# A change to a kernel

A Trainium2 kernel in raw Bass. Each change is traced through the code before it is run; then its result is given, and at the end why.

## The inputs

From the reference program:

~~~python
kernel_name = 'mk_flamingo_gated_d1_seqx_r4_3ae2ac'
~~~

The reference program's inputs, by name, type and shape:

~~~text
x: float32 [8, 512, 256]
ctx_1024: float32 [8, 512, 256]
g_xattn: float32 [1]
g_ffn: float32 [1]
L0_xattn_Wq: float32 [256, 256]
L0_xattn_bq: float32 [256]
L0_xattn_Wk: float32 [256, 256]
L0_xattn_bk: float32 [256]
L0_xattn_Wv: float32 [256, 256]
L0_xattn_bv: float32 [256]
L0_xattn_Wo: float32 [256, 256]
L0_xattn_bo: float32 [256]
L0_ffn_clip_x: float32 [1]
L0_ffn_clip_down: float32 [1]
L0_ffn_w_gate: float32 [704, 256]
L0_ffn_w_up: float32 [704, 256]
L0_ffn_w_down: float32 [256, 704]
~~~

## The kernel

This version passes the check below. Parts that the changes do not touch are left out, as marked.

~~~python
from contextlib import ExitStack
import concourse.bass as bass
from concourse import mybir
F32 = mybir.dt.float32
BF16 = mybir.dt.bfloat16
I16 = mybir.dt.int16
ALU = mybir.AluOpType
ACT = mybir.ActivationFunctionType
AX = mybir.AxisListType
RMAX = bass.bass_isa.ReduceOp.max
P = 128
B, S, D, H = 8, 512, 256, 16
DK = D // H
NC = S // P
DC = D // P
CT = B * P
BANK = 512
I = 704
IC = (I + P - 1) // P
IL = I - (IC - 1) * P
EPS = 1e-5
# ... lines 22 to 36 stand in the diff
        sp.dma_start(tile[at:at + n * DK], k_stack[kc, h, first * DK:(first + n) * DK, :]).then_inc(loaded, 16)
        at += n * DK
def copy_queries(sp, q_stack, what, q_copied):
    c, dst, src = what
    done = q_copied[c]
    rows = q_stack[c].rearrange("h (r d) x -> h r (d x)", d=DK)
    sp.dma_start(rows[:, slice(*dst), :], rows[:, slice(*src), :]).then_inc(done, 16)
def bcast_rows(vec, n):
    return vec.rearrange("(a n) -> a n", a=1).to_broadcast([P, n])
# ... lines 46 to 51 left out
    for _ in range(count):
        nc.tensor.matmul(out, weights, moving, start=True, stop=True)
class Chain:
    def __init__(self, eng, sem):
        self.eng, self.sem, self.n = eng, sem, 0
    def __call__(self, ins):
        self.n += 1
        ins.then_inc(self.sem, 1)
        self.eng.wait_ge(self.sem, self.n)
KRING = 4
PARTS = 3
NT = NC * B
TB = 4
GB = 3
HALF = P // 2
# ... lines 67 to 69 left out
def load_couple(sp, p, k_stack, q_stack, mixed, odd, both, loaded):
    def rows(tile, stack, h, plan, chunks=NC):
        at = 0
# ... lines 73 to 82 left out
def prepare(nc, sem, x, ctx_in, wq, bq, wk, bk, wv, bv, wg, wu, wd, k_stack, q_stack, keep):
    wT, wd_T, w_scale, wd_row = keep["wT"], keep["wd_T"], keep["w_scale"], keep["wd_row"]
    stacked, vpad, xb, cb, drow, drq = (keep[n] for n in ("stacked", "vpad", "xb", "cb", "drow", "drq"))
    x_v = x.rearrange("b (c p) d -> c p b d", p=P)
    c_v = ctx_in.rearrange("b (c p) d -> c p b d", p=P)
    UB, PSLOTS = 3, 4
    with ExitStack() as es:
        def sb(name, shape, dt=F32):
            return es.enter_context(nc.sbuf_tensor(name, shape, dt))
# ... lines 92 to 103 left out
        parts = sb("parts", [P, GB, 3, CT], BF16)
# ... lines 105 to 122 left out
        s = {n: sem(n) for n in (
# ... lines 124 to 127 left out
        x_loaded = [sem(f"x_loaded{i}") for i in range(2)]
        c_loaded = [sem(f"c_loaded{i}") for i in range(2)]
        TR = 2 * DC * 2
        UN = 8
        GROUPS = 2 * DC
        EARLY_TURNS = 2
        START = ((), (4,), (5,), (6, 7), (8, 9), (10, 11), (12, 13), (14, 15))
        def group(c, g):
            return (g // DC, g % DC) if c == 0 else (g % 2, g // 2)
# ... lines 137 to 153 left out
        def normalised(c, i):
            return c + 1 if i == (1 if c else 3) and c + 1 < NC else None
        def v_turn(c, i):
# ... lines 157 to 165 stand in the diff
                def load_ctx(c):
                    sp.dma_start(cb[:, c % 2], c_v[c]).then_inc(c_loaded[c % 2], 16)
                def load_x(c):
# ... lines 169 to 173 left out
                for dst, src in ((bk_s, bk), (bq_s, bq)):
                    for dc in range(DC):
                        sp.dma_start(dst[:, dc:dc + 1], src[dc * P:(dc + 1) * P].rearrange("(h d o) -> d h o", d=DK, o=1),
                                     allow_slow_non_contiguous=True).then_inc(s["b_loaded"], 16)
                sp.dma_start(wv_s[:], wv.rearrange("(c p) n -> p c n", p=P)).then_inc(s["v_w_loaded"], 16)
                sp.dma_start(bv_s[:], bcast_rows(bv, D)).then_inc(s["v_w_loaded"], 16)
# ... lines 180 to 188 left out
                for c in range(NC):
# ... lines 190 to 193 left out
                    for g in range(GROUPS):
                        m, dc = group(c, g)
                        u = c * GROUPS + g
                        if u == NC * GROUPS - 1:
                            for i, count in written_before(u - 1):
                                sp.wait_ge(stacked[i], count)
                            sp.wait_ge(s["transposed"], TR * NC)
                            load_couple(sp, 0, k_stack, q_stack, keep["k_first"], keep["k_odd_first"],
# ... lines 202 to 214 stand in the diff
                add_identity(pool, ident[:], 1.0, s["id_f"])
                add_identity(pool, ident_b[:], 1.0, s["id_b"])
                add_identity(pool, keep["minus"][:], -1.0, s["minus_set"])
                for u in range(NC * UN):
                    g, n = u // 2, u % 2
                    col = slice(n * BANK, (n + 1) * BANK)
                    pool.wait_ge(s["part2_ready"], u + 1)
                    nc.gpsimd.tensor_tensor(parts[:, g % GB, 2, col], rest[:, u % UB, :], parts[:, g % GB, 1, col],
# ... lines 223 to 225 left out
                pool.memset(keep["k_first"][HALF:P, NC - 1, :], 0.0).then_inc(s["k_zeroed"], 1)
                pool.memset(keep["k_odd_first"][0:HALF], 0.0).then_inc(s["k_zeroed"], 1)
# ... lines 228 to 231 left out
            def _(pe):
# ... lines 233 to 327 left out
            def _(act):
# ... lines 329 to 331 left out
                def copy_ctx(k):
# ... lines 333 to 337 left out
                    nc.scalar.activation(cT[:, c % 2, w // 2, (w % 2) * BANK:(w % 2 + 1) * BANK],
                                         psT[:, k % 2, :], ACT.Copy).then_inc(s["c_copied"], 1)
                def store_weights(t):
                    act.wait_ge(s["w_turned"], t + 1)
                    if t < 2 * IC:
                        nc.scalar.activation(
                            wT[:, t // IC, :, (t % IC) * P:(t % IC + 1) * P],
                            psT[:, t % 2, :].bitcast(BF16)[:, 0:2 * P].rearrange("p (c n) -> p c n", n=P),
                            ACT.Copy).then_inc(s["w_stored"], 1)
                    else:
                        nc.scalar.activation(wd_T[:, t - 2 * IC, :], psT[:, t % 2, :].bitcast(BF16)[:, 0:D],
                                             ACT.Copy).then_inc(s["w_stored"], 1)
                def second_part(u):
                    g, n = u // 2, u % 2
                    act.wait_ge(s["rest_ready"], u + 1)
                    nc.scalar.activation(parts[:, g % GB, 1, n * BANK:(n + 1) * BANK], rest[:, u % UB, :],
                                         ACT.Copy).then_inc(s["part2_ready"], 1)
                act.wait_ge(s["ones_set"], 1)
                nc.scalar.activation(warm[:], ones[:, 0:B], ACT.Sqrt).then_inc(s["warmed"], 1)
                def permute(w_p, w_s, loaded, signs):
                    act.wait_ge(s[loaded], 16)
                    step = len(signs)
                    for j, value in enumerate(signs):
                        last = nc.scalar.activation(
                            w_p[:].rearrange("p c (e d h) -> p (c e) d h", e=DC, d=DK)[:, :, :, j::step],
                            w_s[:].rearrange("p c (e h d) -> p (c e) d h", e=DC, d=DK)[:, :, :, j::step],
                            ACT.Copy, scale=value)
# ... lines 365 to 371 left out
                for c in range(NC):
                    for i in range(UN):
                        (m, dc), n = group(c, i // 2), i % 2
                        u = c * UN + i
                        g = u // 2
# ... lines 377 to 383 stand in the diff
                            second_part(u - 1)
                        if c == 0 and i == 1:
                            permute(wq_p, wq_s, "wq_loaded", (1.0,))
# ... lines 387 to 398 left out
                nc.scalar.activation(wd_row[:], psT[:, 0, 0:D], ACT.Copy).then_inc(s["w_stored"], 1)
            @block.vector
            def _(dve):
# ... lines 402 to 485 left out
                nc.vector.tensor_scalar(bk_s[:], bk_s[:], sign[:, 1:2], None, ALU.mult).then_inc(s["bias_signed"], 1)
# ... lines 487 to 514 left out
def maxima(nc, sem, k_stack, q_stack, keep):
    lowest, minus = keep["lowest"], keep["minus"]
    RING = 2
    MIXED = NC - 1
    COUPLES = H // 2
    GROUPS = COUPLES * B
    with ExitStack() as es:
        def head_tile(name):
            return es.enter_context(nc.sbuf_tensor(name, [P, NC, CT], BF16))
# ... lines 524 to 528 left out
        last = es.enter_context(nc.sbuf_tensor("last", [P, 2, 2, S], BF16))
# ... lines 530 to 534 left out
        loaded = [keep["first_loaded"], sem("couple_loaded1")]
        x_scored, c_scored, y_scored, gained, c_copied, y_merged, c_merged, tiles_zeroed, folded = (
            sem("max_" + n) for n in ("x_scored", "c_scored", "y_scored", "gained", "c_copied", "y_merged", "c_merged",
                                      "tiles_zeroed", "folded"))
        with nc.Block() as block:
            @block.sync
            def _(sp):
                for p in range(COUPLES):
                    if p >= 2:
                        sp.wait_ge(y_scored, MIXED * B * (p - 1))
                    if p:
                        load_couple(sp, p, k_stack, q_stack, k_mixed[p % 2], k_odd[p % 2], q_pair[p % 2], loaded[p % 2])
                    first = sum(COPIES_OF_COUPLE[:p])
                    for what in QUERY_COPIES[first:first + COPIES_OF_COUPLE[p]]:
# ... lines 549 to 554 stand in the diff
                for h in range(H):
                    if h < KRING:
                        load_keys(sp, k_stack, 0, h, keep["ks"][:, h, :], keep["k_loaded"][h])
                    sp.dma_start(keep["qs"][:, h, :], q_stack[0, h]).then_inc(keep["q_loaded"][h], 16)
            @block.tensor
            def _(pe):
# ... lines 561 to 596 left out
            def _(pool):
                pool.memset(k_mixed[1][HALF:P, MIXED, :], 0.0).then_inc(tiles_zeroed, 1)
                pool.memset(k_odd[1][0:HALF], 0.0).then_inc(tiles_zeroed, 1)
            @block.scalar
            def _(act):
                for g in range(GROUPS):
# ... lines 603 to 612 left out
                    nc.scalar.activation(dst, ps_c[:], ACT.Copy).then_inc(c_copied, 1)
                nc.scalar.activation(spare[:], keep["zero_w"][:, 0:1], ACT.Exp)
            @block.vector
            def _(dve):
# ... lines 617 to 640 left out
                nc.vector.scalar_tensor_tensor(out=lowest[:, MIXED, :], in0=folds[:, 0, :], scalar=-1.0, in1=folds[:, 1, :],
                                               op0=ALU.mult, op1=ALU.min).then_inc(folded, 1)
def store_sums(sp, rows_out, out_s, stored, some=range(B)):
    for b in some:
        rows = slice(32 * (b % (B // 2)), 32 * (b % (B // 2) + 1))
        sp.dma_start(rows_out[:, :, b, :].rearrange("a (r p) q -> p (a r) q", p=32),
                     out_s[rows, :].rearrange("p (r b q) -> p r b q", b=2, q=P)[:, :, b // (B // 2), :]).then_inc(stored, 16)
def attend(nc, sem, k_stack, q_stack, out_parts, ffn_small, x_first, x_rest, keep):
# ... lines 649 to 653 left out
    PAIRS = H // 2
    CHUNK = NC * PAIRS
    ALL_PAIRS = NC * CHUNK
    LAG = 11
    RING = 12
    BLOCKS = 2 * B
# ... lines 660 to 662 left out
    BANK_HEADS = H // BANKS
    STORE_AT = 26
    BANK_PAIRS = BANK_HEADS // 2
# ... lines 666 to 677 stand in the diff
            if len(group) == 2 and p % RING == RING - 1:
                yield p, 1
                yield p + 1, 1
            else:
                yield p, len(group)
    def groups_before(r):
        return sum(len(list(groups(i))) for i in range(r))
    FIRST_PRESET = 4 * LAG + 4
    def preset(n):
        return n % 4 == 0 and FIRST_PRESET <= n < 4 * ALL_PAIRS
    def shift_at(qc, kc):
        return keep["lowest"][:, kc, bass.ds(qc * P, P)].rearrange("p (a q) -> p a q", a=1)
    with ExitStack() as es:
        def sb(name, shape, dt=F32):
            return es.enter_context(nc.sbuf_tensor(name, shape, dt))
        e = sb("e", [P, RING, QP, BLOCKS, 2])
        partial = sb("partial", [P, QP, len(GROUPS) + 1, 2])
        summed = sb("summed", [P, P])
# ... lines 696 to 700 left out
        (scored, exped, sum_done, recip_ready, recip_copied, pool_scaled, dve_scaled, multiplied,
         gathered, shift_set, bo_loaded, bo_split) = (sem(n) for n in ("scored", "exped", "sum_done", "recip_ready",
# ... lines 703 to 708 left out
        with nc.Block() as block:
            @block.sync
            def _(sp):
# ... lines 712 to 739 left out
                sp.dma_start(out_s[:, 0:D], bcast_rows(bo, D)).then_inc(bo_loaded, 16)
# ... lines 741 to 747 left out
                sp.wait_ge(scored, 2 * (ALL - H + 12))
                for m in range(DC):
                    load_sums(2, m)
                sp.wait_ge(multiplied, ALL_PAIRS - 2 * PAIRS)
# ... lines 752 to 756 left out
            def _(pe):
                def scores(qc, i, half):
# ... lines 759 to 770 left out
                    else:
                        nc.tensor.matmul(bank[:], (plus, minus)[h % 2][:], shift_at(qc, kc).to_broadcast([P, HB, P]),
                                         start=True, stop=False, skip_group_check=True)
                    for j in range(HB):
                        b = half * HB + j
                        last = nc.tensor.matmul(bank[:, j * P:(j + 1) * P], ks[:, i % KRING, b * P:(b + 1) * P],
                                                qs[:, h, b * P:(b + 1) * P], start=False, stop=j == HB - 1,
# ... lines 778 to 785 stand in the diff
                            col = (pair % BANK_PAIRS * 2 + b // HB) * P
                            grp = 32 * (b % HB)
                            v_col = pair * 3 * DK + DK * odd
# ... lines 789 to 793 left out
                def clear(j):
                    nc.tensor.matmul(acc[j][:], plus[:],
                                     zero_w[:, 0:1].to_broadcast([P, BANK]), start=True, stop=False,
# ... lines 797 to 814 left out
                pe.wait_ge(exped, 4 * ALL_PAIRS)
                pe.wait_ge(keep["o_loaded"][0], 16 * DC)
                for n, p in enumerate(range(ALL_PAIRS - LAG, ALL_PAIRS)):
# ... lines 818 to 824 stand in the diff
                def gather(qc, j):
                    act.wait_ge(multiplied, (qc + 1) * CHUNK - PAIRS + BANK_PAIRS * (j + 1))
                    part = slice(j * BANK, (j + 1) * BANK)
                    nc.scalar.activation(out_s[:, part], acc[j][:], ACT.Copy).then_inc(gathered, 1)
                def chunk(qc, first):
                    for j in range(CHUNK):
# ... lines 831 to 833 left out
                        for half in range(4):
                            n = 4 * p + half
                            act.wait_ge(scored, n + 1)
                            nc.scalar.activation(
                                e_at(p, half * HB, (half + 1) * HB).rearrange("p q z i -> p z q i"),
                                ps[n % SCORES][:].rearrange("p (z q i) -> p z q i", z=HB, i=2),
                                ACT.Exp, scale=(DK ** -0.5, -DK ** -0.5)[half // 2]).then_inc(exped, 1)
                            if preset(n + SCORES - 1):
                                act.wait_ge(exped, n)
                                nc.scalar.activation(ps[(n - 1) % SCORES][:].rearrange("p (b q) -> p b q", q=P),
                                                     shift_at((p + 1) // CHUNK, (p + 1) % CHUNK // PAIRS).to_broadcast([P, HB, P]),
                                                     ACT.Copy).then_inc(shift_set, 1)
# ... lines 846 to 859 left out
            def _(pool):
                def split_bias():
                    step = Chain(pool, bo_split)
                    left, parts = out_s[:, 0:D], keep["bo_parts"]
                    mid, low = slice(32, 64), slice(64, 96)
                    pool.wait_ge(bo_loaded, 16)
                    step(nc.gpsimd.tensor_copy(parts[:], left[0:96]))
                    nc.gpsimd.tensor_tensor(left[mid], left[mid], parts[mid], ALU.subtract)
                    step(nc.gpsimd.tensor_tensor(left[low], left[low], parts[low], ALU.subtract))
                    nc.gpsimd.tensor_copy(parts[mid], left[mid])
                    step(nc.gpsimd.tensor_copy(parts[low], left[low]))
                    step(nc.gpsimd.tensor_tensor(left[low], left[low], parts[low], ALU.subtract))
                    step(nc.gpsimd.tensor_copy(parts[low], left[low]))
                pool.memset(keep["ones_w"][:], 1.0 / 32).then_inc(keep["ones_set"], 1)
                split_bias()
                for p in range(ALL_PAIRS):
                    r = p // PAIRS
# ... lines 877 to 882 stand in the diff
            @block.vector
            def _(dve):
                def scale(p):
                    r = p // PAIRS
# ... lines 887 to 892 stand in the diff
                def add_up(p, n, k):
                    dve.wait_ge(exped, 4 * (p + n))
                    t = p % RING
                    nc.vector.tensor_reduce(partial[:, :, k, :], e[:, t:t + n].rearrange("p t q z i -> p q i t z"),
                                            AX.XY, ALU.add).then_inc(sum_done, 1)
                def invert(r, n):
                    done = groups_before(r + 1) + r
                    dve.wait_ge(sum_done, done)
                    nc.vector.tensor_reduce(summed[:].rearrange("p (q i) -> p q i", i=2),
                                            partial[:, :, 0:n, :].rearrange("p q k i -> p q i k"), AX.X, ALU.add
# ... lines 903 to 909 stand in the diff
                                          ).then_inc(recip_copied, 1)
                for r in range(NC * NC):
                    for k, (p, n) in enumerate(groups(r)):
                        if r:
                            if k == 0:
                                dve.wait_ge(sum_done, groups_before(r) + r)
                            if p % PAIRS < PAIRS - 1:
                                for i in range(n):
                                    scale(p + i - PAIRS)
                                if p % PAIRS + n == PAIRS - 1:
                                    scale(p + n - PAIRS)
# ... lines 921 to 935 left out
def ffn(nc, sem, x, out_parts, out, keep):
    wd_T, w_scale, wd_row = keep["wd_T"], keep["w_scale"], keep["wd_row"]
    gates, oT, hs = keep["gates"], keep["oT"], keep["hs"]
    o_v = out.rearrange("b (c p) d -> c p b d", p=P)
    NB = NT // TB
    PAIRS = B // 2
    PAIR_ITEMS = 2 * IC - 1
    ITEMS = NB // 2 * PAIR_ITEMS
# ... lines 944 to 952 left out
    with ExitStack() as es:
        def sb(name, shape, dt=F32):
            return es.enter_context(nc.sbuf_tensor(name, shape, dt))
# ... lines 956 to 958 left out
        tanh_g = sb("tanh_g", [P, 2])
        clip = sb("clip", [P, 2])
        x2 = sb("x2", [P, NT, D])
        xn = sb("xn", [P, NT, D])
# ... lines 963 to 965 left out
        h_scale = sb("h_scale", [P, 3])
        hmax = sb("hmax", [P, NB // 2 * PAIR_ITEMS // 2])
        gscale = sb("gscale", [P, 2 * IC])
        row = sb("row", [P, D])
        s = {n: sem("f_" + n) for n in (
# ... lines 971 to 975 left out
        written = sem("f_written")
# ... lines 977 to 985 left out
        with keep["projecting"] as e1:
            def sb1(name, shape, dt=F32):
                return e1.enter_context(nc.sbuf_tensor(name, shape, dt))
# ... lines 989 to 998 left out
            with nc.Block() as block:
                @block.sync
                def _(sp):
# ... lines 1002 to 1008 left out
                def _(pool):
                    add_identity(pool, ident_f[:], 1.0, s["id_f"])
                    for n in range(NT // 2):
# ... lines 1012 to 1018 left out
                        nc.gpsimd.tensor_tensor(x2[:, t, :], xn[:, t, :], given, ALU.add).then_inc(s["x2_ready"], 1)
# ... lines 1020 to 1022 left out
                def _(pe):
# ... lines 1024 to 1039 left out
                def _(act):
                    act.wait_ge(keep["small_loaded"], 16 * 5)
                    nc.scalar.activation(tanh_g[:], gates[:, 0:2], ACT.Tanh).then_inc(s["tanh_ready"], 1)
                    nc.scalar.activation(minus_exp[:], gates[:, 2:4], ACT.Exp, scale=-1.0).then_inc(s["exp_ready"], 1)
                    act.wait_ge(s["tanh_ready"], 1)
                    def scaled(n):
                        act.wait_ge(keep["y_ready"], n + 1)
                        nc.scalar.activation(xn[:, 2 * n:2 * n + 2, :],
                                             psY[:, n % SLOTS, :].rearrange("p (a d) -> p a d", a=2), ACT.Copy,
                                             scale=tanh_g[:, 0:1]).then_inc(s["y_scaled"], 1)
# ... lines 1050 to 1072 left out
                def _(dve):
# ... lines 1074 to 1085 left out
                    def scale_and_shift(c):
# ... lines 1087 to 1095 left out
                        nc.vector.scalar_tensor_tensor(out=nbias[:, t], in0=mv[:, t, 0], scalar=-1.0, in1=newton[:, t],
                                                       op0=ALU.mult, op1=ALU.mult).then_inc(s["shift_ready"], 1)
# ... lines 1098 to 1127 left out
                    step(nc.vector.tensor_scalar(gscale[:], w_scale[:, 0:2 * IC], x_scale[:, 1:2], None, ALU.mult))
        GB, UB, SB = 2, 4, 6
        POOL_I = (1, 3, 5, 7, 9)
        with ExitStack() as e2:
            xi = e2.enter_context(nc.sbuf_tensor("xi", [P, 2, DC, BANK], I16))
            xqT = e2.enter_context(nc.sbuf_tensor("xqT", [P, 2, DC, BANK], BF16))
            sil = e2.enter_context(nc.sbuf_tensor("sil", [P, SB, BANK], F32))
            up = e2.enter_context(nc.sbuf_tensor("up", [P, 2, BANK], F32))
            ones_row = e2.enter_context(nc.sbuf_tensor("ones_row", [1, P], F32))
            top = e2.enter_context(nc.sbuf_tensor("top", [1, 1], F32))
            psG = e2.enter_context(nc.psum_tensor("psG", [P, GB, BANK], F32))
# ... lines 1139 to 1145 stand in the diff
            def wait_product(eng, k):
                dve_n, pool_n = counts(k + 1)
                eng.wait_ge(s["h_dve"], dve_n)
                if pool_n:
                    eng.wait_ge(s["h_pool"], pool_n)
            def wait_up(pe, k):
                if by_pool(k):
# ... lines 1153 to 1155 left out
            with nc.Block() as block:
                @block.scalar
                def _(act):
# ... lines 1159 to 1168 left out
                    for n in range(NB):
                        for i, k in enumerate(items_of(n)):
# ... lines 1171 to 1174 left out
                            nc.scalar.activation(sil[:, k % SB, :], psG[:, k % GB, :], ACT.Silu,
                                                 scale=gscale[:, j:j + 1]).then_inc(s["sil_ready"], 1)
                            if by_pool(k):
# ... lines 1178 to 1180 left out
                                nc.scalar.activation(up[:, m % 2, :], psU[:, k % UB, :], ACT.Copy,
                                                     scale=gscale[:, IC + j:IC + j + 1]).then_inc(s["u_ready"], 1)
# ... lines 1183 to 1197 left out
                def _(dve):
# ... lines 1199 to 1204 left out
                    def part_max(part):
                        wait_product(dve, 2 * part + 1)
# ... lines 1207 to 1210 left out
                    for n in range(NB):
                        for i, k in enumerate(items_of(n)):
                            j = tile_of(k)
                            if not by_pool(k):
                                dve.wait_ge(s["sil_ready"], k + 1)
                                nc.vector.scalar_tensor_tensor(
                                    out=hs[:, k, :], in0=psU[:, k % UB, :],
                                    scalar=gscale[:, IC + j:IC + j + 1], in1=sil[:, k % SB, :],
                                    op0=ALU.mult, op1=ALU.mult).then_inc(s["h_dve"], 1)
                            if i == (2 if n else 4) and n + 1 < NB:
# ... lines 1221 to 1223 left out
                    step(part_max(ITEMS // 2 - 1))
                    nc.vector.tensor_reduce(amax[:, 2:3], hmax[:], AX.X, ALU.max).then_inc(s["hmax_ready"], 1)
                    dve.wait_ge(s["hmax_turned"], 1)
                    nc.vector.tensor_reduce(top[:], turned_max[0:1, 0:P], AX.X, ALU.max).then_inc(s["top_ready"], 1)
                    dve.wait_ge(s["hmax_all"], 1)
# ... lines 1229 to 1235 stand in the diff
                    for k in range(ITEMS):
                        if by_pool(k):
                            m = counts(k)[1]
                            pool.wait_ge(s["u_ready"], m + 1)
                            nc.gpsimd.tensor_tensor(hs[:, k, :], up[:, m % 2, :], sil[:, k % SB, :],
                                                    ALU.mult).then_inc(s["h_pool"], 1)
                @block.tensor
                def _(pe):
                    spin(nc, 4, psG[:, 1, :], wT[:, 0, 0, 0:P], wT[:, 0, 0, 0:BANK])
                    for n in range(NB):
                        pe.wait_ge(s["xqT_ready"], n + 1)
                        for i, k in enumerate(items_of(n)):
# ... lines 1248 to 1258 left out
                            if k >= GB:
                                pe.wait_ge(s["sil_ready"], k - GB + 1)
                            for w, dst, slot in ((0, psG, k % GB), (1, psU, k % UB)):
                                if w == 1 and k >= UB:
                                    wait_up(pe, k - UB)
                                for half in range(2 if j == IC - 1 else 1):
                                    rows = slice(half * IL, (half + 1) * IL) if j == IC - 1 else slice(0, P)
# ... lines 1266 to 1270 left out
                    pe.wait_ge(s["rounded"], DC * NB)
# ... lines 1272 to 1280 left out
        with ExitStack() as e3:
            RING = 2 * PAIR_ITEMS
            hq = e3.enter_context(nc.sbuf_tensor("hq", [P, RING, BANK], BF16))
            hi = e3.enter_context(nc.sbuf_tensor("hi", [P, PAIR_ITEMS, BANK], I16))
            def halves(n):
                a, z = readers_end(n - 1) if n else 0, readers_end(n)
# ... lines 1287 to 1299 stand in the diff
                @block.vector
                def _(dve):
                    def clipped(a, z, conversions):
                        dve.wait_ge(s["h_rounded"], conversions)
# ... lines 1304 to 1366 stand in the diff
    with ExitStack() as ctx:
        def sem(name):
            return ctx.enter_context(nc.semaphore(name))
        def sb(name, shape, dt):
            return ctx.enter_context(nc.sbuf_tensor(name, shape, dt))
        V_LEN = (H // 2) * 3 * DK
        sizes = (("qs", H * CT // 2), ("vpad", NC * B * V_LEN), ("ks", KRING * CT // 2), ("out_s", 4 * BANK))
        arena = sb("arena", [P, NT // TB * IC * BANK], F32)
        at, piece = 0, {}
        for name, size in sizes:
            piece[name] = arena[:, at:at + size]
            at += size
        assert at <= NT // TB * IC * BANK
        tokens = piece["qs"].rearrange("p (m i b d) -> p m i b d", m=2, i=2, d=D)
        keep = {
            "wd_T": sb("wd_T", [P, IC, D], BF16),
            "w_scale": sb("w_scale", [P, 2 * IC + DC], F32),
            "wd_row": sb("wd_row", [P, D], F32),
# ... lines 1385 to 1388 left out
            "ones_set": sem("ones_w_set"),
            "y_ready": sem("y_ready"),
# ... lines 1391 to 1402 left out
            "k_loaded": [sem(f"k_loaded{i}") for i in range(KRING)],
            "q_loaded": [sem(f"q_loaded{h}") for h in range(H)],
            "o_loaded": [sem(f"o_loaded{c}") for c in range(NC)],
            "small_loaded": sem("small_loaded"),
            "wT_dram": keep_wT,
            "x_rest": piece["vpad"][:, 0:(NC - 1) * B * D].rearrange("p (c b d) -> p c b d", c=NC - 1, d=D),
            "x_first": piece["ks"].rearrange("p (b d) -> p b d", d=D),
            "x_loaded": [sem(f"x_again{c}") for c in range(NC)],
            "stored": sem("stored"),
        }
        with ExitStack() as att:
            keep["lowest"] = att.enter_context(nc.sbuf_tensor("lowest", [P, NC, S], BF16))
            keep["plus"] = att.enter_context(nc.sbuf_tensor("plus", [P, P], BF16))
            keep["minus"] = att.enter_context(nc.sbuf_tensor("minus", [P, P], BF16))
# ... lines 1417 to 1422 stand in the diff
            keep["wT"] = turned_weights.enter_context(nc.sbuf_tensor("wT", [P, 2, DC, IC * P], BF16))
            prepare(nc, sem, x, ctx_in, wq, bq, wk, bk, wv, bv, wg, wu, wd, k_stack, q_stack, keep)
            maxima(nc, sem, k_stack, q_stack, keep)
            turned_weights.close()
            keep["turning"], keep["projecting"] = ExitStack(), ExitStack()
            keep["psX"] = keep["turning"].enter_context(nc.psum_tensor("psX", [P, DC, BANK], F32))
            keep["psY"] = keep["projecting"].enter_context(nc.psum_tensor("psY", [P, SCORES + 2, BANK], F32))
            attend(nc, sem, k_stack, q_stack, out_parts, (wo, bo, g_x, g_f, clip_x, clip_d),
                   x[:, 0:P, :].rearrange("b p d -> p b d"), x[:, P:S, :].rearrange("b (c p) d -> c p b d", p=P), keep)
        ffn(nc, sem, x, out_parts, out, keep)
# ... lines 1433 to 1450 left out
~~~

## The check

Each version is built for the chip and then run in the instruction-level simulator with its race detector on. The run must end, and the outputs must be finite and agree with the reference within bounds. A version can fail by a data race, a semaphore race, a deadlock, NaN or inf, wrong values, a read of memory that it has not written, or a refusal by the build. The simulator fills memory that was never written with NaN and refuses most reads of bytes that still belong to an earlier tile. The race detector takes semaphore waits and drains, with what follows from them, as order. Queue order serves between TensorE's matmuls and transposes, except in the row-tile case below; on another engine it does not order a compute instruction's write after an earlier compute instruction's read, whatever the distance. It also counts as data races, when nothing orders them, two engines on one PSUM bank and 32-partition quadrant, reads included; two matmuls from different row tiles of one tiling mode into one bank and quadrant; and two Pool instructions in which different Q7 cores both read or both write the same 16 partitions, the cores being counted from each operand's start partition. A wait on an engine's compute instruction covers its earlier compute instructions. Most reads of SBUF or PSUM bytes last written under another tensor's name are refused, padding included.

## Change 1, to the kernel above

~~~diff
--- before.py
+++ after.py
@@ -22,15 +22,18 @@
 QMAX = 127.0
 MAGIC = 12582912.0
 LOWEST = -3.0e38
-K_WRITTEN = (0, 1, 2)
+K_WRITTEN = (0, 1, 2, 3, 4)
+K_AT_LAST = (0, 1, 2)
 Q_WRITTEN = (0, 3, 6)
-WRITES = len(K_WRITTEN)
-K_READ = ((0, 3), (0, 3), (0, 2))
+K_READ = ((0, 4), (1, 4))
 Q_COPIED = (((1, 8, 3), (0, 7, 3)), ((2, 6, 3), (0, 4, 3)))
 K_MAX_ROWS = ((0, 2), (0, 2))
 Q_MAX_ROWS = ((0, 1), (0, 1), (3, 1), (3, 1))
 QUERY_COPIES = [(c, *rows) for c in range(4) for rows in Q_COPIED]
 COPIES_OF_COUPLE = (2, 1, 1, 1, 1, 1, 1, 0)
+def copy_last_keys(sp, k_stack, k_copied):
+    rows = k_stack[3].rearrange("h (r d) x -> h r (d x)", d=DK)
+    sp.dma_start(rows[:, 3:5, :], rows[:, 0:2, :]).then_inc(k_copied, 16)
 def load_keys(sp, k_stack, kc, h, tile, loaded):
     at = 0
     for first, n in K_READ:
@@ -157,9 +160,16 @@
             if c == 0 and i < B // 2:
                 return i
             return B // 2 + i // 2 if c == 1 and i % 2 else None
+        def rows_written(u):
+            c, g = u // GROUPS, u % GROUPS
+            if group(c, g)[0]:
+                return Q_WRITTEN
+            return K_WRITTEN if c < NC - 1 else K_AT_LAST
+        def writes(i, u):
+            return sum(len(rows_written(v)) for v in range(i, u, GB))
         def written_before(u):
             for i in range(GB):
-                yield i, 16 * WRITES * len(range(i, u, GB))
+                yield i, 16 * writes(i, u)
         with nc.Block() as block:
             @block.sync
             def _(sp):
@@ -202,13 +212,13 @@
                                         keep["q_first"], keep["first_loaded"])
                         sp.wait_ge(s["part2_ready"], 2 * (u + 1))
                         sp.wait_ge(s["part3_ready"], 2 * (u + 1))
-                        stack, written = ((k_stack, K_WRITTEN), (q_stack, Q_WRITTEN))[m]
+                        stack = (k_stack, q_stack)[m]
                         h0 = dc * (H // DC)
-                        for part, r in enumerate(written):
+                        for at, r in enumerate(rows_written(u)):
                             sp.dma_start(stack[c, h0:h0 + H // DC, r * DK:(r + 1) * DK, :].rearrange("h d x -> d h x"),
-                                         parts[:, u % GB, part, :]).then_inc(stacked[u % GB], 16)
+                                         parts[:, u % GB, at % PARTS, :]).then_inc(stacked[u % GB], 16)
                 for i in range(GB):
-                    sp.wait_ge(stacked[i], 16 * WRITES * len(range(i, NC * 2 * DC, GB)))
+                    sp.wait_ge(stacked[i], 16 * writes(i, NC * 2 * DC))
             @block.gpsimd
             def _(pool):
                 pool.memset(ones[:], 1.0).then_inc(s["ones_set"], 1)
@@ -377,7 +387,7 @@
                         bias = (bk_s, bq_s)[m]
                         act.wait_ge(s["projected"], u + 1)
                         if g >= GB and n == 0:
-                            act.wait_ge(stacked[g % GB], 16 * WRITES * (g // GB))
+                            act.wait_ge(stacked[g % GB], 16 * writes(g % GB, g))
                         nc.scalar.activation(parts[:, g % GB, 0, n * BANK:(n + 1) * BANK], psP[:, u % PSLOTS, :],
                                              ACT.Identity, bias=bias[:, dc:dc + 1]).then_inc(s["part1_ready"], 1)
                         if u:
@@ -549,6 +559,7 @@
                         copy_queries(sp, q_stack, what, keep["q_copied"])
                 sp.dma_start(keep["wT_dram"], keep["wT"][:]).then_inc(keep["wT_saved"], 16)
                 sp.wait_ge(keep["wT_saved"], 16)
+                sp.wait_ge(keep["k_copied"], 16)
                 for c in range(NC):
                     sp.wait_ge(keep["q_copied"][c], 16 * len(Q_COPIED))
                 sp.wait_ge(y_scored, MIXED * B * (COUPLES - 1))
@@ -666,12 +677,16 @@
     GATHER_AT = [LAG - PAIRS + BANK_PAIRS * (j + 1) for j in range(BANKS)]
     SUMS_STEPS = {STEPS - H + 4 + 4 * c + 2 * m: (c, m) for c in range(2) for m in range(DC)}
     Q_STEPS = {STEPS - H + h + 2 * h // 3: h for h in range(H)}
-    POOL_BLOCKS = (6, 12, 12, 14, 14, 14, 15, 15)
+    POOL_BLOCKS = (0, 5) + (BLOCKS,) * (PAIRS - 2)
     END_BLOCKS = 6
     FIRST_GROUPS = ((0,), (1, 2), (3, 4), (5, 6), (7,))
     GROUPS = ((0, 1), (2, 3), (4, 5), (6,), (7,))
     def pool_share(p):
         return END_BLOCKS if p >= ALL_PAIRS - PAIRS else POOL_BLOCKS[p % PAIRS]
+    def by_pool(p):
+        return sum(pool_share(i) > 0 for i in range(p))
+    def by_dve(p):
+        return sum(pool_share(i) < BLOCKS for i in range(p))
     def groups(r):
         for group in GROUPS if r else FIRST_GROUPS:
             p = r * PAIRS + group[0]
@@ -778,8 +793,9 @@
                                                 skip_group_check=True)
                     last.then_inc(scored, 1)
                 def times_v(p):
-                    pe.wait_ge(pool_scaled, p + 1)
-                    pe.wait_ge(dve_scaled, p + 1)
+                    if by_pool(p + 1):
+                        pe.wait_ge(pool_scaled, by_pool(p + 1))
+                    pe.wait_ge(dve_scaled, by_dve(p + 1))
                     kc, pair = p % CHUNK // PAIRS, p % PAIRS
                     for odd in range(2):
                         for b in range(B):
@@ -818,7 +834,7 @@
                     if n < SCORES:
                         project_item(nc, n, ps[n], keep)
                     times_v(p)
-                pe.wait_ge(dve_scaled, ALL_PAIRS)
+                pe.wait_ge(dve_scaled, by_dve(ALL_PAIRS))
                 project_item(nc, SCORES, recip_v, keep)
             @block.scalar
             def _(act):
@@ -877,6 +893,8 @@
                     if p % PAIRS == 0:
                         pool.wait_ge(recip_ready, r + 1)
                     share = pool_share(p)
+                    if share == 0:
+                        continue
                     part = e_at(p, 0, share)
                     nc.gpsimd.tensor_tensor(part, part, by_pairs(recip[:, r % 2, :], share), ALU.mult
                                             ).then_inc(pool_scaled, 1)
@@ -887,6 +905,8 @@
                     if p % PAIRS == 0:
                         dve.wait_ge(recip_copied, r + 1)
                     share = pool_share(p)
+                    if share == BLOCKS:
+                        return
                     part = e_at(p, share, BLOCKS)
                     nc.vector.tensor_tensor(part, part, by_pairs(recip_v[:, (r % 2) * P:(r % 2 + 1) * P], BLOCKS - share),
                                             ALU.mult).then_inc(dve_scaled, 1)
@@ -903,7 +923,7 @@
                                             ).then_inc(sum_done, 1)
                     dve.wait_ge(sum_done, done + 1)
                     if r >= 2:
-                        dve.wait_ge(pool_scaled, (r - 1) * PAIRS)
+                        dve.wait_ge(pool_scaled, by_pool((r - 1) * PAIRS))
                     nc.vector.reciprocal(recip[:, r % 2, :], summed[:]).then_inc(recip_ready, 1)
                     dve.wait_ge(recip_ready, r + 1)
                     nc.vector.tensor_copy(recip_v[:, (r % 2) * P:(r % 2 + 1) * P], recip[:, r % 2, :]
@@ -1139,7 +1159,7 @@
             psU = e2.enter_context(nc.psum_tensor("psU", [P, UB, BANK], F32))
             turned_max, spread_max = (psX[:, i, :] for i in range(2))
             def by_pool(k):
-                return k % PAIR_ITEMS in POOL_I
+                return k % PAIR_ITEMS in POOL_I and k != ITEMS - 2
             def counts(k):
                 pool_n = sum(by_pool(i) for i in range(k))
                 return k - pool_n, pool_n
@@ -1229,7 +1249,6 @@
                     step(nc.vector.tensor_tensor(h_scale[:, 0:1], clip[:, 1:2], spread_max[:, 0:1], ALU.mult))
                     step(nc.vector.tensor_scalar(h_scale[:, 1:2], h_scale[:, 0:1], 1.0 / QMAX, None, ALU.mult))
                     step(nc.vector.reciprocal(h_scale[:, 2:3], h_scale[:, 1:2]))
-                    step(nc.vector.tensor_scalar(row[:], wd_row[:], h_scale[:, 1:2], tanh_g[:, 1:2], ALU.mult, ALU.mult))
                 @block.gpsimd
                 def _(pool):
                     pool.memset(ones_row[:], 1.0).then_inc(s["ones_row_set"], 1)
@@ -1287,13 +1306,24 @@
                 return ((a, a + IC // 2), (a + IC // 2, z))
             def in_ring(a, z, size):
                 return slice(a % size, a % size + z - a)
+            def tokens(t):
+                return slice(t * P, (t + 1) * P)
+            LAST_SLOT = 0
+            def place(n, t0, t1):
+                slot = LAST_SLOT if n == NB - 1 and t0 == TB - 1 else n % 4
+                return psD[:, slot, t0 * D:t1 * D]
+            ENDS = ((0, 2), (2, 3), (3, 4))
+            row_ready = sem("f_row_ready")
             psD = e3.enter_context(nc.psum_tensor("psD", [P, 4, 2 * BANK], F32))
             with nc.Block() as block:
                 @block.scalar
                 def _(act):
-                    for n in range(NB):
+                    for t in range(TB):
+                        nc.scalar.activation(hi[:, 0:IC, tokens(t)], hs[:, 0:IC, tokens(t)], ACT.Copy,
+                                             scale=h_scale[:, 2:3]).then_inc(s["h_rounded"], 1)
+                    for n in range(1, NB):
                         if n >= 2:
-                            act.wait_ge(s["hq_ready"], n - 1)
+                            act.wait_ge(s["hq_ready"], TB + n - 2)
                         for a, z in halves(n):
                             nc.scalar.activation(hi[:, in_ring(a, z, PAIR_ITEMS)], hs[:, a:z], ACT.Copy,
                                                  scale=h_scale[:, 2:3]).then_inc(s["h_rounded"], 1)
@@ -1304,63 +1334,72 @@
                         return nc.vector.tensor_scalar(hq[:, in_ring(a, z, RING)], hi[:, in_ring(a, z, PAIR_ITEMS)], -QMAX - 1.0, QMAX,
                                                        ALU.max, ALU.min)
                     HALF = TB // 2
-                    def scaled(n, half):
-                        if half == 0:
-                            dve.wait_ge(s["down_ready"], n + 1)
-                        t = slice(n * TB + HALF * half, n * TB + HALF * (half + 1))
+                    def scaled(n, part, t0, t1):
+                        if part == 0 or n == NB - 1:
+                            dve.wait_ge(s["down_ready"], n + part + 1 if n == NB - 1 else n + 1)
+                        t = slice(n * TB + t0, n * TB + t1)
                         nc.vector.tensor_tensor(
-                            xn[:, t, :], psD[:, n % 4, half * BANK:(half + 1) * BANK].rearrange("p (t d) -> p t d", d=D),
-                            row[:].rearrange("p (a d) -> p a d", a=1).to_broadcast([P, HALF, D]), ALU.mult
+                            xn[:, t, :], place(n, t0, t1).rearrange("p (t d) -> p t d", d=D),
+                            row[:].rearrange("p (a d) -> p a d", a=1).to_broadcast([P, t1 - t0, D]), ALU.mult
                         ).then_inc(s["down_used"], 1)
-                    def summed(n, half):
-                        dve.wait_ge(s["down_used"], 2 * n + half + 1)
-                        t = slice(n * TB + HALF * half, n * TB + HALF * (half + 1))
+                    def summed(n, part, t0, t1):
+                        dve.wait_ge(s["down_used"], 2 * n + part + 1)
+                        t = slice(n * TB + t0, n * TB + t1)
                         nc.vector.tensor_tensor(xn[:, t, :], xn[:, t, :], x2[:, t, :], ALU.add).then_inc(s["sum_ready"], 1)
-                    for n in range(NB):
-                        (a, middle), (_, z) = halves(n)
-                        if n == 0:
-                            clipped(a, middle, 1)
-                            a = middle
+                    for t in range(TB):
+                        dve.wait_ge(s["h_rounded"], t + 1)
+                        nc.vector.tensor_scalar(hq[:, 0:IC, tokens(t)], hi[:, 0:IC, tokens(t)], -QMAX - 1.0, QMAX,
+                                                ALU.max, ALU.min).then_inc(s["hq_ready"], 1)
+                    nc.vector.tensor_scalar(row[:], wd_row[:], h_scale[:, 1:2], tanh_g[:, 1:2], ALU.mult, ALU.mult
+                                            ).then_inc(row_ready, 1)
+                    for n in range(1, NB):
+                        (a, _), (_, z) = halves(n)
                         if n >= 4:
                             dve.wait_ge(s["down_ready"], n - 3)
-                        clipped(a, z, 2 * n + 2).then_inc(s["hq_ready"], 1)
-                        if n:
-                            scaled(n - 1, 0)
-                            scaled(n - 1, 1)
-                            summed(n - 1, 0)
-                            summed(n - 1, 1)
-                    scaled(NB - 1, 0)
-                    summed(NB - 1, 0)
-                    scaled(NB - 1, 1)
-                    summed(NB - 1, 1)
+                        clipped(a, z, TB + 2 * n).then_inc(s["hq_ready"], 1)
+                        if n == 1:
+                            dve.wait_ge(row_ready, 1)
+                        for half in range(2):
+                            scaled(n - 1, half, half * HALF, (half + 1) * HALF)
+                        for half in range(2):
+                            summed(n - 1, half, half * HALF, (half + 1) * HALF)
+                    for part, (t0, t1) in enumerate(ENDS):
+                        scaled(NB - 1, part, t0, t1)
+                        summed(NB - 1, part, t0, t1)
                 @block.tensor
                 def _(pe):
                     spin(nc, 6, psD[:, 3, 0:BANK], wd_T[:, 0, 0:P], wd_T[:, 0:2, :])
                     for n in range(NB):
-                        pe.wait_ge(s["hq_ready"], n + 1)
+                        if n:
+                            pe.wait_ge(s["hq_ready"], TB + n)
                         if n >= 4:
                             pe.wait_ge(s["down_used"], 2 * (n - 3))
                         for t in range(TB):
+                            if n == 0:
+                                pe.wait_ge(s["hq_ready"], t + 1)
+                            if (n, t) == (NB - 1, TB - 1):
+                                pe.wait_ge(s["down_used"], 2 * (LAST_SLOT + NB // 2 + 1))
                             for j in range(IC - 1):
                                 k = (halves(n)[0][0] + j) % RING
-                                nc.tensor.matmul(psD[:, n % 4, t * D:(t + 1) * D], hq[:, k, t * P:(t + 1) * P],
+                                nc.tensor.matmul(place(n, t, t + 1), hq[:, k, t * P:(t + 1) * P],
                                                  wd_T[:, j, :], start=j == 0, stop=False)
                             rows = slice(n % 2 * IL, (n % 2 + 1) * IL)
                             k = (n // 2 * PAIR_ITEMS + IC - 1) % RING
-                            last = nc.tensor.matmul(psD[:, n % 4, t * D:(t + 1) * D], hq[rows, k, t * P:(t + 1) * P],
+                            last = nc.tensor.matmul(place(n, t, t + 1), hq[rows, k, t * P:(t + 1) * P],
                                                     wd_T[rows, IC - 1, :], start=False, stop=True)
-                        last.then_inc(s["down_ready"], 1)
+                            if t + 1 == TB or n == NB - 1 and t:
+                                last.then_inc(s["down_ready"], 1)
                 @block.sync
                 def _(sp):
                     for n in range(NB):
-                        for half in range(2):
-                            sp.wait_ge(s["sum_ready"], 2 * n + half + 1)
-                            c, b0 = n * TB // B, n * TB % B + 2 * half
-                            t = n * TB + 2 * half
-                            sp.dma_start(o_v[c, :, b0:b0 + 2, :], xn[:, t:t + 2, :]).then_inc(written, 16)
-                    sp.wait_ge(written, 16 * 2 * NB)
+                        for part, (t0, t1) in enumerate(ENDS if n == NB - 1 else ((0, 2), (2, 4))):
+                            sp.wait_ge(s["sum_ready"], 2 * n + part + 1)
+                            c, b0 = n * TB // B, n * TB % B
+                            sp.dma_start(o_v[c, :, b0 + t0:b0 + t1, :], xn[:, n * TB + t0:n * TB + t1, :]
+                                         ).then_inc(written, 16)
+                    sp.wait_ge(written, 16 * (2 * NB + 1))
 def flamingo_block(nc, x, ctx_in, g_x, g_f, wq, bq, wk, bk, wv, bv, wo, bo, clip_x, clip_d, wg, wu, wd, out):
-    k_stack = nc.dram_tensor("k_stack", [NC, H, WRITES * DK, CT], BF16, kind="Internal").ap()
+    k_stack = nc.dram_tensor("k_stack", [NC, H, len(K_WRITTEN) * DK, CT], BF16, kind="Internal").ap()
     q_stack = nc.dram_tensor("q_stack", [NC, H, P, CT], BF16, kind="Internal").ap()
     keep_wT = nc.dram_tensor("keep_wT", [P, 2, DC, IC * P], BF16, kind="Internal").ap()
     out_parts = nc.dram_tensor("out_parts", [NC, D, B, P], F32, kind="Internal").ap()
@@ -1417,6 +1456,7 @@
             keep["zero_w"] = keep["vpad"][:, NC - 1, B - 1, DK:DK + 1].bitcast(BF16)
             keep["stacked"] = [sem(f"stacked{i}") for i in range(GB)]
             keep["first_loaded"] = sem("first_loaded")
+            keep["k_copied"] = sem("last_keys_copied")
             keep["q_copied"] = [sem(f"q_copied{c}") for c in range(NC)]
             keep["wT_saved"], keep["wT_loaded"] = sem("wT_saved"), sem("wT_loaded")
             turned_weights = ExitStack()
~~~

### Trace

1. Hunks in order.
 - Constants: `K_WRITTEN` grows from 3 to 5 row blocks, `K_AT_LAST` is new, `WRITES` goes, `K_READ` becomes `((0, 4), (1, 4))`, and `copy_last_keys` is defined with a semaphore argument `k_copied`.
 - prepare: `rows_written`, `writes` and a changed `written_before`, all about semaphores `stacked[0..2]`.
 - prepare, sync: the store loop takes `at % PARTS`, and the final wait changes.
 - prepare, scalar: the wait before `parts` part 0 is rewritten.
 - maxima, sync: `sp.wait_ge(keep["k_copied"], 16)` is added.
 - attend: `POOL_BLOCKS` has entries 0 and 16; `by_pool` and `by_dve` count `pool_scaled` and `dve_scaled`; `times_v`, the final pe wait and the wait in `invert` use them; the Pool loop skips a share of 0 and DVE's `scale` returns at a share of `BLOCKS`.
 - ffn: `by_pool(k)` excludes `ITEMS - 2`; the `row` product moves to the third stage, which gets per-token rounding, `place`, `ENDS` and `row_ready`.
 - flamingo_block: `k_stack` is sized by `len(K_WRITTEN)`; `keep["k_copied"]` is created.

2. Key layout in DRAM. Before, rows held parts 0, 1, 2 and the read `(0,3),(0,3),(0,2)` gave 0 1 2 0 1 2 0 1. Now the store writes `at % PARTS` for at = 0..4, so 0 1 2 0 1. The read `(0,4)` gives 0 1 2 0 and `(1,4)` gives 1 2 0 1. The sequence is the same eight blocks of 16 rows, 128 partitions. `k_stack` has 5 * 16 = 80 rows, and the furthest read ends at block 5. In bounds.

3. Are the `stacked` counts consistent? GB = 3, GROUPS = 4. For c = 0, `group(0, g)` gives m = 0, 0, 1, 1; for c >= 1, m = 0, 1, 0, 1. Key units of chunks 0..2 post five DMAs, key units of chunk 3 post three, query units three. `writes(i, u)` sums exactly `rows_written(v)` over v = i, i+3, ... below u. For g = 3: `writes(0, 3)` covers v = 0 only, 5, so scalar waits for 80, which are the five stores of unit 0. For g = 15: `writes(0, 15)` covers v = 0, 3, 6, 9, 12, the earlier users of slot 0. The last wait takes u = 16. The store loop and the waits draw on one function, so they agree.

4. What does chunk 3 hold? `rows_written` gives `K_AT_LAST = (0, 1, 2)` for c = NC - 1 = 3. Blocks 3 and 4 of `k_stack[3]` are therefore not written by prepare. `load_keys` for kc = 3 reads block 3 in its first piece and block 4 in its second. Something else must write them. `copy_last_keys` is built for that: `rows[:, 3:5, :]` from `rows[:, 0:2, :]` on `k_stack[3]`, incrementing `k_copied` by 16. Blocks 0 and 1 are parts 0 and 1, which is what blocks 3 and 4 should hold, so its body is right.

5. Who calls `copy_last_keys`? The name occurs in the diff once, at its `def`. The maxima hunk at old line 549 adds one line, the wait; its context shows `copy_queries(sp, q_stack, what, keep["q_copied"])`, no key copy. The prepare hunk at 202 ends at the `stacked` wait and `@block.gpsimd`, again without a call.
 Could a call be in lines left out? Those are untouched by the change, and the name did not exist in the passing version; an executed call there would have been a name error at build. The hunk offsets agree as well: +3 after the first, +10 after the second, +11 after maxima's, +15, +16, +18, +20, then +19, matching every header, so no hunk is missing between them.

6. Who increments `k_copied`? It is created in `keep["k_copied"] = sem("last_keys_copied")`, a fresh semaphore new in this change. The only increment in the text is `.then_inc(k_copied, 16)` inside the uncalled function. Untouched lines cannot name the key `"k_copied"` usefully, since it was not in `keep` before. The semaphore stays at 0.

7. The wait `sp.wait_ge(keep["k_copied"], 16)` is unconditional. It stands on the sync queue after the couple loop and the `wT_saved` wait, and before the waits on `q_copied` and the loads of `ks` and `qs`. Sync never passes it: the key and query loads of attention are not issued, the block of maxima does not end on sync, and no output is stored. This is a hang on every schedule. The unwritten blocks 3 and 4 of step 4 would otherwise be read, but those reads are behind this wait or in attend, which is later.

8. Does anything fail before it? Maxima's loads use `K_MAX_ROWS = ((0, 2), (0, 2))`, blocks 0 and 1, which all chunks write. The first couple's load follows `written_before(u - 1)`, u = 15, hence all units below 14; unit 14 is the key unit of chunk 3, dc = 1, later heads. The bounds are computed by the same sums as in step 3, so no new race shows there. A remaining use of `WRITES` in left-out lines would be a build error; no printed line keeps one.

9. Attend, briefly. `POOL_BLOCKS = (0, 5, 16, ...)`: p % 8 = 0 belongs to DVE alone, 1 is split at 5, 2..7 belong to Pool alone; the last eight pairs are split at 6. `by_pool(1)` = 0, and `if by_pool(p + 1):` skips a zero wait. `by_pool(3)` = 2 and `by_dve(3)` = 2, which match the increments after p = 2. A Pool skip at share 0 comes after its `recip_ready` wait, and DVE's return at 16 comes after its `recip_copied` wait. `invert` at r = 2 waits for `by_pool(8)` = 7, the first round's Pool count. These close.

10. Ffn, briefly. `hq_ready` gets TB = 4 from token slices, then one per n; pe waits t + 1 at n = 0 and TB + n later. `h_rounded` reaches 4 + 2n by n, matching `TB + 2 * n`. `ENDS` posts three `down_ready` in the last trip, at t = 1, 2, 3, giving NB, NB + 1, NB + 2, and DVE waits `n + part + 1` = NB + part. Output stores number 2 * (NB - 1) + 3 = 2 * NB + 1, as the wait says. The last token goes to `psD[:, 0]`; with NB = 8 pe waits `down_used` 2 * (0 + 4 + 1) = 10, both uses of n = 4, the slot's previous trip. Closed.

11. Weighing. The counts in prepare, attend and ffn hold in the printed lines. The new wait on `k_copied` has no producer, since `copy_last_keys` is never issued. It is certain on every schedule and precedes the only other consequence, the read of unwritten key blocks of chunk 3. The forecast is a hang in maxima on the sync queue.

Verdict before the run: it deadlocks (chance of passing: 3 in 100).

### Result

The version deadlocked.

~~~text
DeadlockException: Deadlock detected!
simulate(): machine quiescent with 5 timeline(s) still parked — deadlock:
  Core 0: SP is stuck at I-1468 (EventSemaphore, just before kernel.py:40): last_keys_copied (Sem136) is 0 and must be >= 16. Nothing found on this core adds to it.
  Core 0: DVE is stuck at I-3877 (EventSemaphore, just before kernel.py:916): barrier_Pool_Activation_PE_DVE_SP_release (Sem97) is 0 and must be >= 1. PL I-3882 (EventSemaphore, just before kernel.py:889) would add 4, but comes 1 instruction after I-3881, where PL is stuck; 4 more instructions would add to it.
  Core 0: ACT is stuck at I-3873 (EventSemaphore, just before kernel.py:853): barrier_Pool_Activation_PE_DVE_SP_release (Sem97) is 0 and must be >= 1. PL I-3882 (EventSemaphore, just before kernel.py:889) would add 4, but comes 1 instruction after I-3881, where PL is stuck; 4 more instructions would add to it.
  Core 0: PE is stuck at I-3875 (EventSemaphore, just before kernel.py:787): barrier_Pool_Activation_PE_DVE_SP_release (Sem97) is 0 and must be >= 1. PL I-3882 (EventSemaphore, just before kernel.py:889) would add 4, but comes 1 instruction after I-3881, where PL is stuck; 4 more instructions would add to it.
  Core 0: PL is stuck at I-3881 (EventSemaphore, just before kernel.py:889): barrier_Pool_Activation_PE_DVE_SP_gather (Sem96) is 3 and must be >= 4. SP I-3878 (Drain, just before kernel.py:755) would add 1, but comes 28 instructions after I-1468, where SP is stuck; 16 more instructions would add to it.
~~~

## Trying a fix

Steps 5 to 7 found it: the wait for `last_keys_copied` (Sem136) at 16 leaves SP at I-1468. The other four engines wait at the block's barrier. The repair must issue `copy_last_keys` after prepare's `stacked` waits and before that wait.

~~~diff
--- before.py
+++ after.py
@@ -558,4 +558,5 @@
                     for what in QUERY_COPIES[first:first + COPIES_OF_COUPLE[p]]:
                         copy_queries(sp, q_stack, what, keep["q_copied"])
+                copy_last_keys(sp, k_stack, keep["k_copied"])
                 sp.dma_start(keep["wT_dram"], keep["wT"][:]).then_inc(keep["wT_saved"], 16)
                 sp.wait_ge(keep["wT_saved"], 16)
~~~

One copy adds exactly the 16 awaited. Its source blocks 0 and 1 are complete after prepare's final waits, and the couple loads read only those blocks, so writing blocks 3 and 4 meets no reader before the wait. Attention then finds all five blocks. The risk is a second fault in the attend or ffn changes that the hang hid, or a count in a left-out line; the printed counts close. Chance of passing: 88 in 100.

The patched version passed the check.

The run confirms that the added call ends the deadlock and that the patched version passes; it was not run on a chip. The patch cures the fault, with no added wait and nothing of the change given up. By the same reasoning the call could stand before the couple loop of maxima, but that was not run. That the couple loads "read only those blocks" rests partly on the left-out body of `load_couple`. The attend and ffn hunks were not tested alone.

## Why change 1 failed

The deciding rule comes from the code and the message: a wait needs an increment that is actually issued, and a `def` issues none.

Before the change, `K_READ` read only row blocks that `K_WRITTEN` had stored for each chunk, and there was no such wait. A chip would hang too; the Trainium skill's page on debugging hangs lists unsatisfiable semaphore waits as a cause.

The trace in hindsight. Steps 5 to 7 decided it, and they hold but for one remark. Step 5 says that its list of header offsets matches every header, but the list stops at +19; the last two headers stand at +30 and +39, which also fit their hunks.

Step 5 reasoned about left-out lines, ruling out a call there because the name was new; the message bears this out. The blocks of chunk 3 that prepare leaves unwritten, named in step 4, are filled by the call in the patched version. Its passing run agrees with the closures in steps 3, 9 and 10 within the simulator, though it tested none of them alone.

To carry over. When a change adds a helper that both writes data and increments a new semaphore, look for a call of it as well as for the wait; a definition increments nothing, and one missing call leaves both a wait without a producer and bytes without a writer.
